# A change to a kernel

A Trainium2 kernel in raw Bass. Each change is traced through the code before it is run; then its result is given, and at the end why.

## The inputs

The reference program's inputs, by name, type and shape:

~~~text
x: float32 [2, 2048, 512]
ctx_1024: float32 [2, 77, 512]
L0_attn_W_in: float32 [1552, 512]
L0_attn_conv_w: float32 [1536, 4]
L0_attn_conv_b: float32 [1536]
L0_attn_A_param: float32 [16]
L0_attn_dt_bias: float32 [16]
L0_attn_W_out: float32 [512, 512]
L0_xattn_q_w: float32 [512, 512]
L0_xattn_q_b: float32 [512]
L0_xattn_k_w: float32 [512, 512]
L0_xattn_k_b: float32 [512]
L0_xattn_v_w: float32 [512, 512]
L0_xattn_v_b: float32 [512]
L0_xattn_o_w: float32 [512, 512]
L0_xattn_o_b: float32 [512]
L0_ffn_slot_query: float32 [1, 16, 512]
L0_ffn_d_Wq: float32 [512, 512]
L0_ffn_d_Wk: float32 [512, 512]
L0_ffn_d_Wv: float32 [512, 512]
L0_ffn_d_Wo: float32 [512, 512]
L0_ffn_d_bq: float32 [512]
L0_ffn_d_bk: float32 [512]
L0_ffn_d_bv: float32 [512]
L0_ffn_d_bo: float32 [512]
L0_ffn_c_Wq: float32 [512, 512]
L0_ffn_c_Wk: float32 [512, 512]
L0_ffn_c_Wv: float32 [512, 512]
L0_ffn_c_Wo: float32 [512, 512]
L0_ffn_c_bq: float32 [512]
L0_ffn_c_bk: float32 [512]
L0_ffn_c_bv: float32 [512]
L0_ffn_c_bo: float32 [512]
L0_ffn_e_ln_g: float32 [16, 512]
L0_ffn_e_ln_b: float32 [16, 512]
L0_ffn_e_W1: float32 [16, 512, 2048]
L0_ffn_e_b1: float32 [16, 2048]
L0_ffn_e_Wg: float32 [16, 512, 2048]
L0_ffn_e_bg: float32 [16, 2048]
L0_ffn_e_W2: float32 [16, 2048, 512]
L0_ffn_e_b2: float32 [16, 512]
~~~

## The kernel

This version passes the check below. Parts that the changes do not touch are left out, as marked.

~~~python
from contextlib import ExitStack
import concourse.bass as bass
import concourse.mybir as mybir
F32 = mybir.dt.float32
ALU = mybir.AluOpType
ACT = mybir.ActivationFunctionType
AX = mybir.AxisListType
P = 128
BATCH, SEQ, D = 2, 2048, 512
TOKENS = BATCH * SEQ
TILES = TOKENS // P
CHUNKS = SEQ // P
KC = D // P
HEADS = 16
HD = D // HEADS
HG = P // HD
GROUPS = HEADS // HG
# ... lines 18 to 21 left out
CTX = 77
SLOTS = 16
SROWS = HEADS * SLOTS
SM = SROWS // P
EXPERTS = 16
# ... lines 27 to 30 left out
UNIT = 4096
UNITS = 6
FQ = F // 4
def broadcast(ap, shape):
    return ap.broadcast_to(shape)
# ... lines 36 to 50 left out
        self.nc, self.tag, self.stack, self.arena, self.room, self.used, self.taken, self.lends = nc, tag, ExitStack(), arena, room, 0, [], lends
# ... lines 52 to 58 left out
    def sb(self, name, shape):
        size = 1
        for n in shape[1:]:
            size *= n
        if self.arena is not None and self.used + size <= self.room:
            flat = self.arena[0:shape[0], self.used:self.used + size]
            self.used += size
            return shaped(flat, shape)
        return self.stack.enter_context(self.nc.sbuf_tensor(f"{self.tag}_{name}", shape, F32))
    def banks(self, n=8):
        return [self.stack.enter_context(self.nc.psum_tensor(f"{self.tag}_bank{i}", [P, 512], F32)) for i in range(n)]
    def sem(self, name):
        self.taken.append(self.nc.alloc_semaphore(f"{self.tag}_{name}"))
        return self.taken[-1]
    def sems(self, *names):
        return {n: self.sem(n) for n in names}
    def pair(self, name):
        return [self.sem(f"{name}{i}") for i in range(2)]
# ... lines 77 to 82 stand in the diff
class Place:
    def __init__(self, space, at, end):
        self.space, self.at, self.end = space, at, end
    def sb(self, shape):
        size = 1
        for n in shape[1:]:
            size *= n
        flat = self.space[0:shape[0], self.at:self.at + size]
        self.at += size
        assert self.at <= self.end
        return shaped(flat, shape)
def shaped(flat, shape):
    names = "abcd"[:len(shape) - 1]
    dims = dict(zip(names, shape[1:]))
    return flat.rearrange(f"p ({' '.join(names)}) -> p {' '.join(names)}", **dims)
def wait_later(eng, sem, value):
    if not isinstance(value, int) or value > 0:
        eng.wait_ge(sem, value)
# ... lines 101 to 130 left out
        last = nc.scalar.activation(conv[:, m0 + i, :], bank[:, i * BT:(i + 1) * BT], ACT.Identity, bias=convb[:, m0 + i:m0 + i + 1], scale=taps[:, m0 + i, HALO:TAPS])
# ... lines 132 to 155 left out
        last = nc.gpsimd.tensor_tensor(conv, conv, product[:, k, :, :], ALU.add)
# ... lines 157 to 172 left out
def tables_stage(nc, io, hold):
    with Stage(nc, "tab", hold["arena"], PROJ0_AT, lends=True) as st:
# ... lines 175 to 189 left out
        norm = st.sb("norm", [P, HEADS, CHUNKS])
# ... lines 191 to 208 left out
        bank = [hold["score_banks"][:, i, :] for i in range(4)] + [b[:] for b in turns + proj]
# ... lines 210 to 224 left out
        with nc.Block() as block:
# ... lines 226 to 429 left out
            def _(dve):
# ... lines 431 to 443 left out
                for b in range(BATCH):
                    dve.wait_ge(s["v_ready"], b + 1)
                    nc.vector.tensor_tensor(vtok[:, b, :], bank[4 + b][0:CTX, :], vb[:], ALU.add).then_inc(s["vtok_ready"], 1)
# ... lines 447 to 468 left out
                nc.vector.tensor_tensor(norm[:], pos[:, 1, :, :], cume[:, 1, :, :], ALU.mult).then_inc(s["norm_steps"], 1)
                nc.vector.reciprocal(rate[:, 0, :, :].rearrange("p c (h g) -> p c g h", g=GROUPS), by_head(cume[:, 0, :, :])).then_inc(s["tables_done"], 1)
                dve.wait_ge(s["norm_steps"], 2)
                nc.vector.reciprocal(rnorm[:], norm[:]).then_inc(s["norm_steps"], 1)
# ... lines 473 to 487 left out
def norm_stats(nc, sem, x, stats):
    for i in range(len(x)):
        last = nc.vector.bn_stats(stats[:, i, 0:6], x[i])
    last.then_inc(sem, 1)
def norm_factors(nc, dve, sem, first, n, stats):
# ... lines 493 to 497 left out
        last = nc.vector.bn_aggr(stats[:, i, 6:8], stats[:, i, 0:6])
    last.then_inc(sem, 1)
    dve.wait_ge(sem, first + 2)
    nc.vector.tensor_tensor(var, var, stats[:, 0:n, 7:8], ALU.add).then_inc(sem, 1)
# ... lines 502 to 510 left out
        dve.wait_ge(sem, first + 7 + 3 * i)
        last = nc.vector.scalar_tensor_tensor(y, t, 1.5, y, ALU.add, ALU.mult)
        last.then_inc(sem, 1)
# ... lines 514 to 525 stand in the diff
    dve.wait_ge(sem, first + 3)
    nc.vector.tensor_scalar(y.bitcast(INT), var.bitcast(INT), 1, None, ALU.logical_shift_right).then_inc(sem, 1)
    dve.wait_ge(sem, first + 4)
# ... lines 529 to 534 left out
    dve.wait_ge(sem, first + COLUMN_STEPS)
    return nc.vector.tensor_scalar(stats[:, 0, 11:12], stats[:, 0, 6:7], y, -1.0, ALU.mult, ALU.mult)
def layernorm(nc, dve, sem, first, x, stats, out):
    norm_stats(nc, sem, x, stats)
    norm_factors(nc, dve, sem, first, len(x), stats)
    for i in range(len(x)):
        last = nc.vector.tensor_scalar(out[i], x[i], stats[:, i, 6:7], stats[:, i, 9:10], ALU.subtract, ALU.mult)
    return last
def mixer_parts(nc, io, hold, st):
# ... lines 544 to 549 left out
    yT = st.sb("yT", [P, BATCH, D])
    xr = [st.sb(f"xr{i}", [P, BATCH, D]) for i in range(2)]
    stats = [st.sb(f"stats{i}", [P, BATCH, 12]) for i in range(2)]
    x_in = [hold["z"][:, i, :, :] for i in range(2)]
    x1 = [st.sb("x1", [P, BATCH, D]), hold["x1_spare"]]
    bank, SC = hold["banks"], hold["score_banks"]
# ... lines 556 to 562 left out
    LAST = CHUNKS - 1
# ... lines 564 to 567 left out
    def load_rates(sp, c):
        wait_later(sp, s["yT_done"], 2 * (c - 1))
        for h in range(HG):
            sp.dma_start(rateT[c % 2][h * HD:(h + 1) * HD, :, :], broadcast(rate_v[c, h].unsqueeze(0), [HD, BATCH * GROUPS, P])).then_inc(rate_in[c % 2], 16)
    def load_residual(sp, c):
        wait_later(sp, s["res_done"], 2 * (c - 1))
# ... lines 574 to 596 left out
    def score(pe, c):
        at, conv = (c % 2) * P, hold["conv"][c // 2 % 2]
        wait_later(pe, s["res_done"], 2 * c)
# ... lines 600 to 645 left out
    def weigh_x(dve, c):
        dve.wait_ge(s["x_turned"], c + 1)
        wait_later(dve, s["y_done"], c)
        nc.vector.tensor_tensor(xs[:].rearrange("p (h d) -> p h d", h=HEADS), XTURN[:].rearrange("p (h d) -> p h d", h=HEADS),
                                broadcast(hold["decay"][:, c, :].unsqueeze(2), [P, HEADS, HD]), ALU.mult).then_inc(s["xs_done"], 1)
    def mask_scores(dve, c):
        dve.wait_ge(s["scores_done"], c + 1)
        for h in range(HG):
            nc.vector.tensor_tensor(scores[:, h, :, :], SCORE[h].rearrange("p (g l) -> p g l", g=GROUPS),
                                    broadcast(hold["tri"][:].unsqueeze(1), [P, GROUPS, P]), ALU.mult).then_inc(s["scores_masked"], 1)
# ... lines 656 to 662 left out
    def rate_outputs(dve, c):
        dve.wait_ge(s["y_done"], c + 1)
        dve.wait_ge(rate_in[c % 2], 16 * HG * (c // 2 + 1))
        wait_later(dve, s["out_done"], 2 * c)
        for b in range(BATCH):
            nc.vector.tensor_tensor(yT[:, b, :], Y[:], rateT[c % 2][:, b * GROUPS:(b + 1) * GROUPS, :].rearrange("p g t -> p (g t)"), ALU.mult).then_inc(s["yT_done"], 1)
    def residual(dve, c):
        u = c % 2
        dve.wait_ge(x_arrived[u], 16 * (c // 2 + 1))
        wait_later(dve, s["x1_done"], c - 1)
        for b in range(BATCH):
            dve.wait_ge(s["out_done"], 2 * c + b + 1)
            nc.vector.tensor_tensor(xr[u][:, b, :], outputs(c)[b], x_in[u][:, b, :], ALU.add).then_inc(s["res_done"], 1)
    def norm(dve, c):
        u = c % 2
        dve.wait_ge(s["res_done"], 2 * c + 2)
        wait_later(dve, s["x1_done"], c - 1)
        norm_stats(nc, s["ln_step"], [xr[u][:, b, :] for b in range(BATCH)], stats[u])
        norm_factors(nc, dve, s["ln_step"], LN_STEPS * c, BATCH, stats[u])
        nc.vector.scalar_tensor_tensor(stats[u][:, :, 11:12], stats[u][:, :, 6:7], -1.0, stats[u][:, :, 9:10], ALU.mult, ALU.mult).then_inc(s["stats_done"], 1)
    return dict(load_turned=load_turned, load_rates=load_rates, load_residual=load_residual, store=store, project=project, turn=turn, score=score,
                add_to_state=add_to_state, weigh_steps=weigh_steps, project_out=project_out, take_b=take_b, take=take, normalise=normalise,
                weigh_x=weigh_x, mask_scores=mask_scores, advance_state=advance_state, rate_outputs=rate_outputs, residual=residual, norm=norm,
                state=state, x1_stored=x1_stored, last_pair=LAST_PAIR)
# ... lines 687 to 691 left out
def fetch_half(sp, io, dst, arrived, e, unit, j):
    kind, half = unit // 2, unit % 2
    if kind < 2:
        src = (io["e_W1"], io["e_Wg"])[kind].rearrange("e (p k) f -> e p (k f)", p=P)[e, :, half * UNIT + j * HALF:half * UNIT + (j + 1) * HALF]
    else:
        src = io["e_W2"].rearrange("e (q p s) n -> e q p (s n)", q=4, p=P)[e, 2 * half + j, :, :]
    sp.dma_start(dst, src).then_inc(arrived, 16)
def fetch_unit(sp, io, dst, arrived, e, unit):
    kind, half = unit // 2, unit % 2
# ... lines 701 to 713 left out
        first = mixer_parts(nc, io, hold, mt)
# ... lines 715 to 718 left out
def cross_rows(nc, io, hold, ring, ring_in, st, first, slots, combine):
    wq, wo, qbias = hold["q_w"], hold["o_w"], hold["qbias"]
    space = hold["space"]
# ... lines 722 to 731 left out
    rden = c.sb([P, HEADS])
    d = Place(space, hold["rows_at"], hold["rows_at"] + 2048)
    yT = d.sb([P, KC, P])
    x1b = [d.sb([P, D]) for i in range(2)]
    xr = d.sb([P, D])
    d = Place(space, hold["tiles_at"], SPACE - 238 - GROUPS)
    x2T = [d.sb([P, KC, P]) for i in range(2)]
    x2 = [d.sb([P, D]) for i in range(2)]
    sp_pr = d.sb([P, SM, P])
# ... lines 741 to 746 stand in the diff
    scores = SC[:, :, 0:HG * CTX].rearrange("p i (h s) -> p i h s", s=CTX)
    probs = pr[:].rearrange("p (i h) s -> p i h s", i=HG)
    s = st.sems("ob_in", "zeros", "mix_turned", "x1T_done", "q_done", "qT_done", "sc_done", "masked", "top_done", "shifted", "exp_done",
                "den_done", "rden_done", "normed", "pr_turned", "prT_done", "av_done", "yT_done", "o_done", "x1b_done",
                "res_done", "ln_step", "stats_done", "x2_done", "x2_turned", "x2T_done", "slot_sc", "slot_step", "slot_shift", "slot_alpha", "slot_exp", "slot_sum",
                "slot_turned", "sp_prT_done", "z_done", "z_added")
    x1_in, x2_stored, x2T_stored = st.pair("x1_in"), st.pair("x2_stored"), st.pair("x2T_stored")
    LAST = TILES - 1
    def load(sp, t, u):
        wait_later(sp, s["mix_turned"], t - 1)
        wait_later(sp, s["x1b_done"], t - 1)
        sp.dma_start(x1[u][:], io["x1"][bass.ds(t * P, P), :]).then_inc(x1_in[u], 16)
    def store_x2(sp, t, u):
        sp.wait_ge(s["x2_done"], t + 1 if not at_end(t) else TILES + 1)
        sp.dma_start(io["x2"][bass.ds(t * P, P), :], x2[u][:]).then_inc(x2_stored[u], 16)
    def store_x2T(sp, t, u):
        sp.wait_ge(s["x2T_done"], t + 1 if not at_end(t) else TILES + 1)
        sp.dma_start(io["x2T"][bass.ds(t * P, P), :], x2T[u][:].rearrange("p k t -> p (k t)")).then_inc(x2T_stored[u], 16)
# ... lines 765 to 782 left out
    def score(pe, t, b):
        pe.wait_ge(s["qT_done"], t + 1)
        if isinstance(t, int) and t == 0:
            pe.wait_ge(mix["scores_masked"], HG * CHUNKS)
        wait_later(pe, s["prT_done"], HG * t)
        for g in range(GROUPS):
            for h in range(HG):
                r = slice(h * HD, (h + 1) * HD)
# ... lines 791 to 797 stand in the diff
            last.then_inc(s["pr_turned"], 1)
    def weigh_values(pe, t, b):
        pe.wait_ge(s["qT_done"], min(t + 2, TILES) if isinstance(t, int) else t + 2)
        for g in range(GROUPS):
            pe.wait_ge(s["prT_done"], GROUPS * t + g + 1)
            for i in range(HG):
                h, r = g * HG + i, i * HD
                last = nc.tensor.matmul(AV[r:r + HD, g * P:(g + 1) * P], hold["v"][:, b, h * HD:(h + 1) * HD], prT[:, h, :],
                                        start=True, stop=True)
        last.then_inc(s["av_done"], 1)
    def project_out(pe, t):
        pe.wait_ge(s["yT_done"], t + 1)
        if isinstance(t, int) and t == 0:
            pe.wait_ge(mix["res_done"], BATCH * CHUNKS)
        if at_end(t):
            pe.wait_ge(s["x2T_done"], t - 1)
# ... lines 814 to 819 stand in the diff
    def at_end(t):
        return isinstance(t, int) and t == LAST
    def late(t):
        return isinstance(t, int) and t == LAST - 1
    def turned_bank(t):
        return SC[:, 2, :] if late(t) else TO[:]
    def slot_bank(t):
        return AV if at_end(t) else SLOT
    def alpha_of(t):
        return last_alpha if at_end(t) else alpha
    def turn_x2(pe, t, u):
        pe.wait_ge(s["x2_done"], t + 1)
# ... lines 832 to 837 left out
    def turn_last_x2(pe):
        pe.wait_ge(s["x2_done"], TILES + 1)
        pe.wait_ge(s["x2T_done"], LAST)
        for k in range(KC):
            last = nc.tensor.transpose(SC[:, 3 - k // 2, (k % 2) * P:(k % 2 + 1) * P], x2[1][:, k * P:(k + 1) * P], hold["ident"][:])
# ... lines 843 to 849 stand in the diff
                                        start=(k == 0), stop=(k == KC - 1))
        last.then_inc(s["slot_sc"], 1)
    def turn_slots(pe, t):
        pe.wait_ge(s["slot_exp"], t + 1)
# ... lines 854 to 857 left out
    def weigh_tokens(pe, t, u):
        pe.wait_ge(s["sp_prT_done"], t + 1)
        for m, to in enumerate((TOK, TO)):
            if m == 0:
                pe.wait_ge(s["x1T_done"], min(t + 4, TILES) if isinstance(t, int) else t + 4)
            else:
                pe.wait_ge(s["res_done"], min(t + 2, TILES) if isinstance(t, int) else t + 2)
# ... lines 865 to 874 left out
    def take_x2T(act, t, u, half):
        act.wait_ge(s["x2_turned"], t + 1)
        wait_later(act, s["slot_sc"], t - 1)
        wait_later(act, x2T_stored[u], 16 * half)
# ... lines 879 to 882 left out
    def slot_exponents(act, t):
# ... lines 884 to 892 left out
        last.then_inc(s["slot_exp"], 1)
    def take_probsT(act, t):
        wait_later(act, s["av_done"], t)
        for g in range(GROUPS):
            act.wait_ge(s["pr_turned"], GROUPS * t + g + 1)
            nc.scalar.activation(prT[:, g * HG:(g + 1) * HG, :].rearrange("p h t -> p (h t)"), SC[0:CTX, g, :], ACT.Copy).then_inc(s["prT_done"], 1)
    def scale_rows(act, t, u, half):
        act.wait_ge(s["stats_done"], t + 1)
        wait_later(act, x2_stored[u], 16 * half)
        wait_later(act, s["z_done"], 2 * t - 2)
        cols = slice(0, D) if not at_end(t) else slice(0, 2 * P)
        nc.scalar.activation(x2[u][:, cols], xr[:, cols], ACT.Identity, bias=stats[:, 0, 11:12], scale=stats[:, 0, 9:10]).then_inc(s["x2_done"], 1)
    LATE_HALF = slice(2 * P, 4 * P)
    def scale_last_half(dve):
        dve.wait_ge(s["stats_done"], TILES)
        dve.wait_ge(x2_stored[1], 16 * (TILES // 2 - 1))
        dve.wait_ge(s["z_done"], 2 * LAST - 2)
        nc.vector.tensor_scalar(x2[1][:, LATE_HALF], xr[:, LATE_HALF], stats[:, 0, 6:7], stats[:, 0, 9:10], ALU.subtract, ALU.mult).then_inc(s["x2_done"], 1)
    def take_last_x2T(dve):
        dve.wait_ge(s["x2_turned"], TILES)
        dve.wait_ge(s["slot_sc"], LAST - 1)
        dve.wait_ge(x2T_stored[1], 16 * (TILES // 2 - 1))
# ... lines 915 to 919 left out
    def take_yT(act, t):
        act.wait_ge(s["av_done"], t + 1)
        wait_later(act, s["o_done"], t)
        nc.scalar.activation(yT[:].rearrange("p k t -> p (k t)"), AV[:], ACT.Copy).then_inc(s["yT_done"], 1)
    def take_scores(dve, t, causal):
        src = scores
        dve.wait_ge(s["sc_done"], t + 1)
        wait_later(dve, s["pr_turned"], HG * t)
        if causal:
            nc.vector.tensor_tensor(probs, src, broadcast(hold["mask"][:].unsqueeze(1).unsqueeze(2), [P, HG, GROUPS, CTX]), ALU.add).then_inc(s["masked"], 1)
            src = probs
            dve.wait_ge(s["masked"], 1 if t == 0 else 2)
        nc.vector.tensor_reduce(top[:].rearrange("p (i h) -> p i h", i=HG), src, AX.X, ALU.max).then_inc(s["top_done"], 1)
# ... lines 933 to 940 left out
    def slot_maxima(dve, t, b):
        st_top = hold["top"][:, b, :]
        dve.wait_ge(s["slot_sc"], t + 1)
        wait_later(dve, s["slot_exp"], t)
        first = 3 * t
        nc.vector.tensor_reduce(tile_top[:], slot_bank(t)[:, 0:SROWS].rearrange("p (m t) -> p m t", m=SM), AX.X, ALU.max).then_inc(s["slot_step"], 1)
        dve.wait_ge(s["slot_step"], first + 1)
        nc.vector.scalar_tensor_tensor(tile_top[:], tile_top[:], SCALE, hold["kbias"][:], ALU.mult, ALU.add).then_inc(s["slot_step"], 1)
        dve.wait_ge(s["slot_step"], first + 2)
        nc.vector.tensor_tensor(new_top[:], st_top, tile_top[:], ALU.max).then_inc(s["slot_step"], 1)
        dve.wait_ge(s["slot_step"], first + 3)
        nc.vector.tensor_tensor(drop[:], st_top, new_top[:], ALU.subtract)
        nc.vector.tensor_tensor(shift[:], hold["kbias"][:], new_top[:], ALU.subtract).then_inc(s["slot_shift"], 1)
        dve.wait_ge(s["slot_shift"], t + 1)
        nc.vector.tensor_copy(st_top, new_top[:])
    def denominators(dve, t):
# ... lines 957 to 959 left out
        wait_later(dve, s["normed"], t)
        nc.vector.reciprocal(rden[:], den[:]).then_inc(s["rden_done"], 1)
    def slot_sums(dve, t, b):
        st_sum = hold["sum"][:, b, :]
        dve.wait_ge(s["slot_exp"], t + 1)
# ... lines 965 to 967 left out
    def add_token(dve, t, b, m):
        z = hold["z"][:, b, m, :]
        dve.wait_ge(s["z_done"], 2 * t + m + 1)
        nc.vector.scalar_tensor_tensor(z, z, alpha_of(t)[:, m:m + 1], (TOK, TO)[m][:], ALU.mult, ALU.add).then_inc(s["z_added"], 1)
# ... lines 972 to 976 left out
    def residual(dve, t, u):
        dve.wait_ge(s["o_done"], t + 1)
        dve.wait_ge(s["x1b_done"], t + 1)
        wait_later(dve, s["x2_done"], t)
        nc.vector.tensor_tensor(xr[:], TO[:], x1b[u][:], ALU.add).then_inc(s["res_done"], 1)
# ... lines 982 to 1005 stand in the diff
            for t in ts:
                body(t, t % 2, t // 2, lambda d, t=t: (t + d) // CHUNKS)
# ... lines 1008 to 1022 left out
    with nc.Block() as block:
        @block.sync
        def _(sp):
# ... lines 1026 to 1028 left out
            for c in range(CHUNKS):
# ... lines 1030 to 1041 left out
                if c == END - 1:
# ... lines 1043 to 1047 left out
                    sp.dma_start(ob[:], broadcast(io["o_b"].rearrange("(o n) -> o n", o=1), [P, D])).then_inc(s["ob_in"], 16)
            def step(t, u, half, seq):
# ... lines 1050 to 1056 left out
                if isinstance(t, int) and t == LAST - 1:
                    slots["fetch_extra"](sp, 0)
                    sp.wait_ge(s["q_done"], TILES)
                    sp.wait_ge(s["x1b_done"], TILES)
                    slots["fetch_extra"](sp, 1)
            tiles(sp, step)
            sp.wait_ge(s["av_done"], TILES)
            slots["fetch_rows"](sp)
            slots["fetch_extra"](sp, 2)
            sp.wait_ge(s["res_done"], TILES)
# ... lines 1067 to 1072 stand in the diff
        def _(pe):
            pe.wait_ge(mix["zeros"], 1)
            for c in range(END):
# ... lines 1076 to 1190 left out
        def _(dve):
# ... lines 1192 to 1222 left out
            def step(t, u, half, seq):
                if before(t, 2):
                    add_tokens(dve, t - 2, seq(-2))
                if ahead(t, 1) and before(t, 1):
                    take_queries(dve, t + 1)
                if isinstance(t, int) and t == 1:
                    first["norm"](dve, END)
                if isinstance(t, int) and t == LAST - 1:
                    slots["invert_sums"](dve, 0)
# ... lines 1232 to 1242 stand in the diff
                    take_scores(dve, t + 1, isinstance(t, int) and (t + 1) % CHUNKS == 0)
                if before(t, 1):
# ... lines 1245 to 1252 stand in the diff
                norm(dve, t)
            tiles(dve, step)
            slot_maxima(dve, LAST, 1)
            add_tokens(dve, LAST - 1, 1)
            slot_sums(dve, LAST, 1)
            dve.wait_ge(s["slot_sum"], 2 * TILES)
            slots["invert_sums"](dve, 1)
            dve.wait_ge(s["slot_alpha"], TILES)
            dve.wait_ge(s["z_added"], 2 * LAST)
            slots["divide_earlier"](dve, last_alpha)
            for m in range(SM):
# ... lines 1264 to 1269 stand in the diff
        def _(pool):
            nc.gpsimd.memset(first["state"][:], 0.0).then_inc(mix["zeros"], 1)
            for q in range(NP, MAIN + 1):
# ... lines 1273 to 1277 left out
            def step(t, u, half, seq):
                if ahead(t, 1):
                    add_bias(pool, t + 1, 1 - u, half + u)
                    normalise(pool, t + 1)
                if isinstance(t, int) and t == 0:
                    pool.wait_ge(mix["res_done"], BATCH * CHUNKS)
# ... lines 1284 to 1290 stand in the diff
                pool.wait_ge(x2_stored[u], 16 * TILES // 2)
                pool.wait_ge(x2T_stored[u], 16 * TILES // 2)
            slots["clear"](pool)
            combine["shift"](pool)
def expert_parts(nc, io, hold, ring, ring_in, st):
    dwv, dwo, space = hold["dwv"], hold["dwo"], hold["space"]
    d = Place(space, D_AT, hold["rows_at"])
    znT = d.sb([P, KC, BATCH, SROWS])
    extra = [[space[:, at + j * HALF:at + (j + 1) * HALF] for j in range(2)] for at in (A_AT, B_AT, C_AT)]
# ... lines 1300 to 1303 left out
    aoT = d.sb([P, GROUPS, BATCH, SLOTS])
# ... lines 1305 to 1309 left out
    d = Place(space, hold["rows_at"], SPACE - 238 - GROUPS)
    pick = d.sb([P, EXPERTS, ROWS])
# ... lines 1312 to 1322 stand in the diff
    dbv, cbk, cbv, cbq = (d.sb([P, GROUPS]) for i in range(4))
    rsum = d.sb([P, BATCH, SM])
    keep = d.sb([P, SM])
    stats = d.sb([P, 16])
    rows = shaped(up[:], [P, 4, P])
    slot, dbo, ln_g, ln_b = (rows[:, i, :] for i in range(4))
# ... lines 1329 to 1338 left out
    TO, AV, TOK, SLOT = hold["banks"]
    bank = hold["all_banks"] = [hold["score_banks"][:, i, :] for i in range(4)] + [AV, SLOT, TOK, TO]
    AO, WO = bank[5], bank[1]
    slot_w_in = hold["slot_w_in"]
    s = st.sems("dbv_in", "rows_in", "small_w_in", "kv_w_in", "cwq_in", "cwo_in", "zeros", "consts", "rsum_done", "zn_done", "shares_done",
                "znT_done", "znT_last", "slots_pe", "aoT_act", "rows_dve", "o_step", "ln_step", "hm_done", "up_done", "silu_done", "gu_done",
# ... lines 1345 to 1348 left out
    Y4_DONE, OT_DONE, V4_OUT, KBD_DONE, VBD_DONE = 1, 2, 3, 4, 5
    K4_OUT, M2_OUT, KB_OUT = 1, 1 + KC, 2 + KC
# ... lines 1351 to 1356 stand in the diff
    def slot_of(unit, e):
        return ring_turn(UNITS * e + unit) % UNITS if isinstance(e, int) else (unit + UNITS - EXTRA) % UNITS
    def uses(unit, e):
        if isinstance(e, int):
            return ring_turn(UNITS * e + unit) // UNITS
        return e - 1 if unit < EXTRA else e
    def unit_of(pe, e, unit):
        i = extra_of(unit, e)
        if i is not None:
# ... lines 1366 to 1371 stand in the diff
            last.then_inc(unit_used[slot_of(unit, e)], 1)
    def wait_done(eng, e):
        if not isinstance(e, int) or e > 0:
            eng.wait_ge(unit_used[slot_of(UNITS - 1, e - 1)], uses(UNITS - 1, e - 1) + 1)
    def expert(pe, e, u, half):
        first = isinstance(e, int) and e == 0
# ... lines 1378 to 1407 left out
        for half in range(2):
            weights = unit_of(pe, e, 4 + half)
            if final and half == 1:
                for i in range(4):
                    down(weights, 2, i)
                for part in range(2):
                    pe.wait_ge(last_in[part], 16)
# ... lines 1415 to 1421 left out
    def masked(dve, e, u):
        wait_later(dve, s["up_done"], 2 * e - 2)
        nc.vector.tensor_tensor(hm[u][:], hT[:], broadcast(pick[:, bass.ds(e, 1), :], [P, KC, ROWS]), ALU.mult)
        nc.vector.tensor_tensor(pm[u][:], quarter[:], broadcast(pick[:, bass.ds(e, 1), :], [P, 4, ROWS]), ALU.mult).then_inc(s["hm_done"], 1)
# ... lines 1426 to 1437 left out
    def experts(eng, body):
        for e in range(EXTRA_AT[-1] // UNITS + 1):
            body(e, e % 2, e // 2)
        with eng.Fori(EXTRA_AT[-1] // UNITS // 2 + 1, EXPERTS // 2 - 1) as i:
# ... lines 1442 to 1444 left out
            body(e, e % 2, e // 2)
    def fetch_extra(sp, unit):
# ... lines 1447 to 1452 stand in the diff
        sp.dma_start(b2, io["slot_rows"][:, 4, :]).then_inc(s["rows_in"], 16)
    def fetch_biases(sp):
        for w, src in ((0, io["e_b1"]), (1, io["e_bg"])):
            sp.dma_start(bias[0:4 * EXPERTS, w, :], src.rearrange("e (q f) -> (e q) f", q=4)).then_inc(s["rows_in"], 16)
    def stream(sp):
# ... lines 1458 to 1466 left out
        def step(e, u, half):
            for unit in range(UNITS):
                if isinstance(e, int) and (extra_of(unit, e) is not None or ring_turn(UNITS * e + unit) < UNITS):
                    continue
                slot = slot_of(unit, e)
                sp.wait_ge(unit_used[slot], uses(unit, e))
                if isinstance(e, int) and e == EXPERTS - 1 and unit == UNITS - 1:
                    fetch_half(sp, io, ring[:, slot, 0:HALF], ring_in[slot], e, unit, 0)
                    src = io["e_W2"].rearrange("e (q p s) n -> e q p (s n)", q=4, p=P)[e, 3, :, :]
# ... lines 1476 to 1484 stand in the diff
            sp.dma_start(dst[:], src.rearrange(layout, p=P)).then_inc(sem, 16)
        combine_weights(cwk, io["c_Wk"], "(p k) n -> p k n", s["kv_w_in"])
        combine_weights(cwv, io["c_Wv"], "(p k) n -> p k n", s["kv_w_in"])
        combine_weights(cwqT, io["c_WqT"], "(k p) n -> p k n", s["cwq_in"])
        sp.wait_ge(unit_used[slot_of(0, EXPERTS - 1)], uses(0, EXPERTS - 1) + 1)
# ... lines 1490 to 1493 left out
    def wait_ring(sp):
        sp.wait_ge(unit_used[slot_of(1, EXPERTS - 1)], uses(1, EXPERTS - 1) + 1)
    def spread_bias(pool):
        pool.wait_ge(s["dbv_in"], 16)
        nc.gpsimd.tensor_copy(dbvb[:], broadcast(dbv[:].unsqueeze(2), [P, GROUPS, ROWS])).then_inc(s["zeros"], 1)
    def constants(pool):
        nc.gpsimd.memset(pick[:], 0.0).then_inc(s["zeros"], 1)
# ... lines 1501 to 1505 left out
        nc.gpsimd.affine_select(out=q4, in_=q4, compare_op=ALU.not_equal, fill=1.0, base=0,
                                pattern=[[-1, 4], [0, BATCH], [-4, SLOTS]], channel_multiplier=1).then_inc(s["consts"], 1)
        p4 = pick[:].rearrange("p e (b r) -> p e b r", b=BATCH)
        nc.gpsimd.affine_select(out=p4, in_=p4, compare_op=ALU.not_equal, fill=1.0, base=0,
                                pattern=[[1, EXPERTS], [0, BATCH], [-1, SLOTS]], channel_multiplier=0).then_inc(s["consts"], 1)
# ... lines 1511 to 1517 left out
    def clear(pool):
        pool.wait_ge(s["small_w_in"], 4 * 16)
        nc.gpsimd.tensor_copy(cbqb[:], broadcast(cbq[:].unsqueeze(2), [P, GROUPS, P])).then_inc(s["zeros"], 1)
# ... lines 1521 to 1534 left out
        half = HG * SLOTS
# ... lines 1536 to 1553 left out
    def multiply(pe):
# ... lines 1555 to 1562 left out
        for i in range(2):
            keep_busy(pe, 4)
            pe.wait_ge(s["ln_step"], (2, 4)[i])
            if i == 0:
                pe.wait_ge(s["consts"], 10)
            nc.tensor.matmul(bank[7][:, i:i + 1], even[:].rearrange("p q r -> p (q r)"), stats[:, (6, 9)[i]:(7, 10)[i]], start=True, stop=True).then_inc(s["slots_pe"], 1)
# ... lines 1569 to 1607 left out
        half = HG * SLOTS
# ... lines 1609 to 1659 left out
    def normalise(dve):
        INT = mybir.dt.int32
        mean, var, off, spread, half, y, t, middle = (stats[:, i:i + 1] for i in (6, 7, 8, 9, 10, 11, 12, 13))
        dve.wait_ge(s["rows_in"], 4 * 16)
        nc.vector.tensor_tensor(slot, slot, dbo, ALU.add).then_inc(s["o_step"], 1)
# ... lines 1665 to 1673 left out
        nc.vector.tensor_tensor(o[:], WO[:, 0:P], slot, ALU.add).then_inc(s["ln_step"], 1)
        dve.wait_ge(s["ln_step"], 1)
        nc.vector.bn_stats(stats[:, 0:6], o[:]).then_inc(s["o_step"], 1)
        dve.wait_ge(s["o_step"], 2)
        nc.vector.bn_aggr(stats[:, 6:8], stats[:, 0:6]).then_inc(s["ln_step"], 1)
        dve.wait_ge(s["slots_pe"], AVERAGED + 1)
        nc.vector.tensor_tensor(off, mean, bank[7][:, 0:1], ALU.subtract).then_inc(s["ln_step"], 1)
        nc.vector.tensor_copy(middle, bank[7][:, 0:1]).then_inc(s["o_step"], 1)
        dve.wait_ge(s["ln_step"], 3)
        nc.vector.scalar_tensor_tensor(spread, off, off, var, ALU.mult, ALU.add).then_inc(s["ln_step"], 1)
# ... lines 1684 to 1687 left out
        nc.vector.tensor_scalar(t, bank[7][:, 1:2], EPS, None, ALU.add).then_inc(s["ln_step"], 1)
        dve.wait_ge(s["ln_step"], 5)
        nc.vector.tensor_scalar(y.bitcast(INT), t.bitcast(INT), 1, None, ALU.logical_shift_right).then_inc(s["ln_step"], 1)
        dve.wait_ge(s["ln_step"], 6)
        nc.vector.tensor_scalar(y.bitcast(INT), y.bitcast(INT), -1.0, float(MAGIC), ALU.mult, ALU.add).then_inc(s["ln_step"], 1)
        for i in range(3):
            dve.wait_ge(s["ln_step"], 7 + 2 * i)
            nc.vector.tensor_scalar(t, y, y, half, ALU.mult, ALU.mult).then_inc(s["ln_step"], 1)
            dve.wait_ge(s["ln_step"], 8 + 2 * i)
            nc.vector.tensor_scalar(y, t, 1.5, y, ALU.add, ALU.mult).then_inc(s["ln_step"], 1)
        dve.wait_ge(s["ln_step"], 13)
# ... lines 1699 to 1703 left out
        nc.vector.tensor_tensor(hm[0][:], turned.rearrange("p (k r) -> p k r", k=KC), broadcast(pick[:, 0:1, :], [P, KC, ROWS]), ALU.mult).then_inc(s["hm_done"], 1)
# ... lines 1705 to 1720 left out
        for src, dst, bias_, ready in ((bank[4], kbd, cbk, K_DONE), (bank[5], vbd, cbv, V_DONE)):
            dve.wait_ge(s["tail_pe"], ready)
            for hh in range(HG):
                r = slice(hh * HD, (hh + 1) * HD)
                last = nc.vector.tensor_tensor(dst[r, :, :, hh, :], src[r, 0:GROUPS * ROWS].rearrange("p (g b q) -> p g b q", g=GROUPS, b=BATCH),
                                               broadcast(bias_[r, :].unsqueeze(2).unsqueeze(3), [HD, GROUPS, BATCH, SLOTS]), ALU.add)
            last.then_inc(s["tail_dve"], 1)
    def take_values(dve, b):
        for i in range(b * SM, (b + 1) * SM):
# ... lines 1730 to 1736 stand in the diff
                tail_act=s["tail_act"], tail_dve=s["tail_dve"], vo_out=s["vo_out"], counts=(M2_OUT, KB_OUT, VBD_DONE))
T2 = 2
def fetch_turned(sp, io, hold, i, u):
    sp.dma_start(hold["x2T"][u][:].rearrange("p t k n -> p t (k n)"),
                 io["x2T"].rearrange("(t p) n -> p t n", p=P)[:, bass.ds(i * T2, T2), :]).then_inc(hold["x2T_in"][u], 16)
# ... lines 1742 to 1748 stand in the diff
    sc = [room.sb([P, T2, SROWS]) for i in range(2)]
    pr = [room.sb([P, T2, SROWS]) for i in range(2)]
    top = [room.sb([P, T2 * HEADS]) for i in range(2)]
    den = room.sb([P, T2 * HEADS])
    rden = [room.sb([P, T2 * HEADS]) for i in range(2)]
    prT = [room.sb([P, T2, SM, P]) for i in range(2)]
    xr = [room.sb([P, T2, D]) for i in range(2)]
    stats = [room.sb([P, T2, 12]) for i in range(2)]
    out = [room.sb([P, T2, D]) for i in range(2)]
    bank = hold["all_banks"]
    SCORES, TURNED, OUT = (bank[4], bank[5]), (bank[2], bank[3]), ((bank[7], bank[6]), (bank[0], bank[1]))
    s = st.sems("sc_done", "sc_out", "top_done", "shifted", "exp_done", "den_done", "rden_done", "normed", "pr_turned", "prT_done",
# ... lines 1761 to 1763 left out
    LAST = STEPS - 1
# ... lines 1765 to 1769 left out
    def load_tokens(sp, i, u):
        wait_later(sp, s["res_done"], i - 1)
# ... lines 1772 to 1783 left out
    def turn(pe, i, u):
        pe.wait_ge(s["normed"], i + 1)
# ... lines 1786 to 1791 left out
    def at_end(i):
        return isinstance(i, int) and i >= LAST - 1
    def add_tokens(pe, i, u):
        pe.wait_ge(s["last_tokens"], 2 * 16)
        pe.wait_ge(s["res_done"], i - 1)
# ... lines 1797 to 1800 left out
    def project_out(pe, i, u, b):
# ... lines 1802 to 1804 left out
        wait_later(pe, s["res_done"], i - 1)
        for j in range(T2):
            for m in range(SM):
                last = nc.tensor.matmul(OUT[u][j][:], prT[u][:, j, m, :], hold["vo"][:, b, m, :], start=(m == 0 and not at_end(i)), stop=(m == SM - 1))
            last.then_inc(s["o_done"], 1)
    def take_scores(dve, i, u, b):
# ... lines 1811 to 1816 left out
        nc.vector.tensor_reduce(top[u][:], sc[u][:].rearrange("p t (h q) -> p (t h) q", q=SLOTS), AX.X, ALU.max).then_inc(s["top_done"], 1)
    def denominators(dve, i, u):
        dve.wait_ge(s["exp_done"], i + 1)
        nc.vector.tensor_reduce(den[:], pr[u][:].rearrange("p t (h q) -> p (t h) q", q=SLOTS), AX.X, ALU.add).then_inc(s["den_done"], 1)
        dve.wait_ge(s["den_done"], i + 1)
        wait_later(dve, s["normed"], i - 1)
        nc.vector.reciprocal(rden[u][:], den[:]).then_inc(s["rden_done"], 1)
    def residual(dve, i, u, half):
        wait_later(dve, s["out_done"], i - 1)
        if at_end(i):
            for j in range(T2):
                dve.wait_ge(s["o_done"], T2 * i + j + 1)
                last = nc.vector.bn_stats(stats[u][:, j, 0:6], sums(i, u, j))
            last.then_inc(s["ln_step"], 1)
            return
        dve.wait_ge(x2_in[u], 16 * (half + 1))
        for j in range(T2):
            dve.wait_ge(s["o_done"], T2 * i + j + 1)
            last = nc.vector.tensor_tensor(xr[u][:, j, :], OUT[u][j][:], x2[u][:, j, :], ALU.add)
        last.then_inc(s["res_done"], 1)
        dve.wait_ge(s["res_done"], i + 1)
        norm_stats(nc, s["ln_step"], [xr[u][:, j, :] for j in range(T2)], stats[u])
    def factors(dve, i, u):
        norm_factors(nc, dve, s["ln_step"], LN_STEPS * i, T2, stats[u])
        nc.vector.scalar_tensor_tensor(stats[u][:, :, 11:12], stats[u][:, :, 6:7], -1.0, stats[u][:, :, 9:10], ALU.mult, ALU.mult).then_inc(s["stats_done"], 1)
# ... lines 1842 to 1971 left out
    return dict(feed=feed, start=start, multiply=multiply, activate=activate, normalise=normalise_all, shift=shift)
def decoder_layer(nc, io):
    with Stage(nc, "all") as keep:
        ring = keep.sb("ring", [P, UNITS, UNIT])
        ring_in = [nc.alloc_semaphore(f"ring_in{i}") for i in range(UNITS)]
        hold = dict(
# ... lines 1978 to 1986 left out
            space=keep.sb("space", [P, SPACE]),
            slot_w_in=nc.alloc_semaphore("slot_w_in"),
        )
        space = hold["space"]
# ... lines 1991 to 2039 left out
def kernel(**inputs):
# ... lines 2041 to 2050 left out
    slot = np.asarray(inputs["L0_ffn_slot_query"]).reshape(SLOTS, D)
# ... lines 2052 to 2061 left out
    io = {name: nc.dram_tensor(f"in_{name}", a.shape, F32, kind="ExternalInput").ap() for name, a in arrays.items()}
# ... lines 2063 to 2070 left out
~~~

## The check

Each version is built for the chip and then run in the instruction-level simulator with its race detector on. The run must end, and the outputs must be finite and agree with the reference within bounds. A version can fail by a data race, a semaphore race, a deadlock, NaN or inf, wrong values, a read of memory that it has not written, or a refusal by the build. The simulator fills memory that was never written with NaN and refuses most reads of bytes that still belong to an earlier tile.

## Change 1, to the kernel above

~~~diff
--- before.py
+++ after.py
@@ -77,6 +77,7 @@
 ROWS = BATCH * SLOTS
 EXTRA_AT = (3, 7, 10, 14, 18)
 EXTRA = len(EXTRA_AT)
+HALF_AT = 8
 HALF = UNIT // 2
 A_AT, B_AT, C_AT, D_AT = 0, UNIT, 2 * UNIT, 3 * UNIT
 SPACE = 3 * UNIT + 9664
@@ -514,12 +515,14 @@
     dve.wait_ge(sem, first + LN_STEPS)
 COLUMN_STEPS = 11
 def norm_column(nc, dve, sem, first, x, stats):
+    nc.vector.bn_stats(stats[:, 0, 0:6], x).then_inc(sem, 1)
+    return column_factors(nc, dve, sem, first, stats[:, 0, 0:6], stats)
+def column_factors(nc, dve, sem, first, parts, stats):
     var, y, t, half = stats[:, 0, 8:9], stats[:, 0, 9:10], stats[:, 0, 10:11], stats[:, 0, 12:13]
     INT = mybir.dt.int32
-    nc.vector.bn_stats(stats[:, 0, 0:6], x).then_inc(sem, 1)
     dve.wait_ge(sem, first + 1)
     nc.vector.memset(var, EPS)
-    nc.vector.bn_aggr(stats[:, 0, 6:8], stats[:, 0, 0:6]).then_inc(sem, 1)
+    nc.vector.bn_aggr(stats[:, 0, 6:8], parts).then_inc(sem, 1)
     dve.wait_ge(sem, first + 2)
     nc.vector.tensor_scalar(var, var, stats[:, 0, 7:8], None, ALU.add)
     nc.vector.tensor_scalar(half, stats[:, 0, 7:8], EPS, -0.5, ALU.add, ALU.mult).then_inc(sem, 1)
@@ -741,6 +744,7 @@
     sp_prT = d.sb([P, SROWS])
     d = Place(space, SPACE - 100, SPACE)
     stats = d.sb([P, 1, 13])
+    last_stats = d.sb([P, 12])
     tile_top, new_top, drop, shift, alpha, last_alpha, tile_sum = (d.sb([P, SM]) for i in range(7))
     SC, (TO, AV, TOK, SLOT) = hold["score_banks"], hold["banks"]
     mix = hold["mix"]
@@ -791,7 +795,7 @@
                 last = nc.tensor.matmul(SC[:, h, g * CTX:(g + 1) * CTX], qT[r, g, :], hold["k"][r, b, g, :], start=True, stop=True)
         last.then_inc(s["sc_done"], 1)
     def turn_probs(pe, t):
-        pe.wait_ge(s["normed"], t + 1 if not at_end(t) else TILES + 1)
+        pe.wait_ge(s["normed"], t + 1)
         for g in range(GROUPS):
             for h in range(HG):
                 last = nc.tensor.transpose(SC[0:CTX, g, h * P:(h + 1) * P], pr[:, h * GROUPS + g, :], hold["ident"][:])
@@ -814,6 +818,12 @@
             pe.wait_ge(s["z_added"], 2 * (t - 1))
         else:
             wait_later(pe, s["x2T_done"], t)
+        if at_end(t):
+            for j, bank in enumerate((TO, AV)):
+                for k in range(KC):
+                    last = nc.tensor.matmul(bank[:, 0:2 * P], yT[:, k, :], wo[:, k, 2 * j * P:2 * (j + 1) * P], start=(k == 0), stop=(k == KC - 1))
+                last.then_inc(s["o_done"], 1)
+            return
         for k in range(KC):
             last = nc.tensor.matmul(TO[:], yT[:, k, :], wo[:, k, :], start=(k == 0), stop=(k == KC - 1))
         last.then_inc(s["o_done"], 1)
@@ -843,7 +853,8 @@
         last.then_inc(s["x2_turned"], 1)
     def slot_scores(pe, t, u):
         pe.wait_ge(s["x2T_done"], t + 1 if not at_end(t) else TILES + 1)
-        wait_later(pe, s["slot_exp"], t)
+        if not at_end(t):
+            wait_later(pe, s["slot_exp"], t)
         for m in range(SM):
             for k in range(KC):
                 last = nc.tensor.matmul(slot_bank(t)[:, m * P:(m + 1) * P], hold["m1"][:, k, m * P:(m + 1) * P], x2T[u][:, k, :],
@@ -982,24 +993,24 @@
     def norm(dve, t):
         dve.wait_ge(s["res_done"], t + 1)
         norm_column(nc, dve, s["ln_step"], COLUMN_STEPS * t, xr[:], stats).then_inc(s["stats_done"], 1)
+    def norm_last(dve, u):
+        first = COLUMN_STEPS * LAST
+        dve.wait_ge(s["x1b_done"], TILES)
+        dve.wait_ge(s["x2_done"], LAST)
+        dve.wait_ge(s["ln_step"], first)
+        for j, (bank, done) in enumerate(((TO, s["ln_step"]), (AV, s["res_done"]))):
+            cols = slice(2 * j * P, 2 * (j + 1) * P)
+            dve.wait_ge(s["o_done"], TILES + j)
+            nc.vector.tensor_tensor(xr[:, cols], bank[:, 0:2 * P], x1b[u][:, cols], ALU.add).then_inc(done, 1)
+            dve.wait_ge(done, first + 1 if j == 0 else TILES)
+            nc.vector.bn_stats(last_stats[:, 6 * j:6 * j + 6], xr[:, cols]).then_inc(s["ln_step"], 1)
+        column_factors(nc, dve, s["ln_step"], first + 2, last_stats[:], stats).then_inc(s["stats_done"], 1)
     def add_bias(pool, t, u, half):
         pool.wait_ge(x1_in[u], 16 * (half + 1))
         wait_later(pool, s["res_done"], t - 1)
         nc.gpsimd.tensor_tensor(x1b[u][:], x1[u][:], ob[:], ALU.add).then_inc(s["x1b_done"], 1)
-    def group_half(half):
-        g = slice(2 * half, 2 * half + 2)
-        part = probs[:, :, g, :]
-        return part, broadcast(rden[:].rearrange("p (i h) -> p i h", i=HG)[:, :, g].unsqueeze(3), [P, HG, 2, CTX])
-    def normalise_half(dve):
-        dve.wait_ge(s["rden_done"], TILES)
-        part, factors = group_half(1)
-        nc.vector.tensor_tensor(part, part, factors, ALU.mult).then_inc(s["normed"], 1)
     def normalise(pool, t):
         pool.wait_ge(s["rden_done"], t + 1)
-        if at_end(t):
-            part, factors = group_half(0)
-            nc.gpsimd.tensor_tensor(part, part, factors, ALU.mult).then_inc(s["normed"], 1)
-            return
         nc.gpsimd.tensor_tensor(pr[:], pr[:], broadcast(rden[:].unsqueeze(2), [P, HEADS, CTX]), ALU.mult).then_inc(s["normed"], 1)
     def tiles(eng, body):
         def alone(*ts):
@@ -1067,6 +1078,10 @@
             slots["fetch_biases"](sp)
             store_x2(sp, LAST, 1)
             store_x2T(sp, LAST, 1)
+            sp.wait_ge(s["slot_sc"], TILES)
+            for u in range(2):
+                sp.wait_ge(x2T_stored[u], 16 * TILES // 2)
+            slots["fetch_half_unit"](sp)
             slots["stream"](sp)
             combine["feed"](sp, slots)
         @block.tensor
@@ -1232,11 +1247,10 @@
                     for m in range(SM):
                         slots["divide_tokens"](dve, 0, m)
                 if at_end(t):
-                    residual(dve, t, u)
-                    norm(dve, t)
+                    norm_last(dve, u)
                     scale_last_half(dve)
+                    slot_maxima(dve, t - 1, seq(-1))
                     take_last_x2T(dve)
-                    slot_maxima(dve, t - 1, seq(-1))
                     slot_sums(dve, t - 1, seq(-1))
                     return
                 if ahead(t, 1):
@@ -1245,8 +1259,6 @@
                     slot_maxima(dve, t - 1, seq(-1))
                 if ahead(t, 1):
                     denominators(dve, t + 1)
-                if isinstance(t, int) and t == LAST - 1:
-                    normalise_half(dve)
                 if before(t, 1):
                     slot_sums(dve, t - 1, seq(-1))
                 residual(dve, t, u)
@@ -1264,6 +1276,8 @@
                 dve.wait_ge(s["z_done"], 2 * LAST + m + 1)
                 slots["add_last"](dve, m, (TOK, TO)[m][:])
             slots["take_last_tokens"](dve)
+            for u in range(2):
+                dve.wait_ge(x2_stored[u], 16 * TILES // 2)
             slots["normalise"](dve)
             combine["normalise"](dve, slots)
         @block.gpsimd
@@ -1284,7 +1298,7 @@
                     nc.gpsimd.memset(hold["z"][:], 0.0).then_inc(s["zeros"], 1)
             tiles(pool, step)
             slots["spread_bias"](pool)
-            pool.wait_ge(s["o_done"], TILES)
+            pool.wait_ge(s["o_done"], TILES + 1)
             slots["constants"](pool)
             pool.wait_ge(s["z_done"], 2 * TILES)
             for u in range(2):
@@ -1312,11 +1326,12 @@
     bias = d.sb([P, 2, FQ])
     hm = [d.sb([P, KC, ROWS]) for i in range(2)]
     pm = [d.sb([P, 4, ROWS]) for i in range(2)]
+    half_unit = d.sb([P, HALF])
     gu = d.sb([P, FQ])
     guT = d.sb([P, 4, P])
-    cbo = d.sb([P, D])
     cbqb = d.sb([P, GROUPS, P])
-    hold["kb2"] = d.sb([P, BATCH, GROUPS, HG * SLOTS])
+    cbo = space[:, C_AT - D:C_AT]
+    hold["kb2"] = shaped(pick[:].rearrange("p e r -> p (e r)"), [P, BATCH, GROUPS, HG * SLOTS])
     d = Place(space, SPACE - 238, SPACE - 100)
     even = d.sb([P, 4, ROWS])
     d = Place(space, SPACE - 72, SPACE)
@@ -1351,6 +1366,7 @@
     unit_used = [st.sem(f"unit_used{i}") for i in range(UNITS)]
     last_in = st.pair("last_in")
     extra_in = [st.sem(f"extra_in{i}") for i in range(EXTRA)]
+    half_in = st.sem("half_in")
     def extra_of(unit, e):
         n = UNITS * e + unit if isinstance(e, int) else None
         return EXTRA_AT.index(n) if n in EXTRA_AT else None
@@ -1366,6 +1382,9 @@
             pe.wait_ge(extra_in[i], 16 if i < 3 else 2 * 16)
             return extra[i]
         pe.wait_ge(ring_in[slot_of(unit, e)], 16 * (uses(unit, e) + 1))
+        if isinstance(e, int) and UNITS * e + unit == HALF_AT:
+            pe.wait_ge(half_in, 16)
+            return [half_unit, ring[:, slot_of(unit, e), HALF:]]
         return [ring[:, slot_of(unit, e), j * HALF:(j + 1) * HALF] for j in range(2)]
     def release(last, e, unit):
         if extra_of(unit, e) is None:
@@ -1447,6 +1466,8 @@
         fetch_unit(sp, io, space[:, (A_AT, B_AT, C_AT)[unit]:(A_AT, B_AT, C_AT)[unit] + UNIT], extra_in[unit], EXTRA_AT[unit] // UNITS, EXTRA_AT[unit] % UNITS)
     def fetch_extra_half(sp, i, j):
         fetch_half(sp, io, extra[i][j], extra_in[i], EXTRA_AT[i] // UNITS, EXTRA_AT[i] % UNITS, j)
+    def fetch_half_unit(sp):
+        fetch_half(sp, io, half_unit[:], half_in, HALF_AT // UNITS, HALF_AT % UNITS, 0)
     def fetch_rows(sp):
         sp.dma_start(dbv[:], io["d_bv"]).then_inc(s["dbv_in"], 16)
         sp.dma_start(rows, io["slot_rows"][:, 0:4, :]).then_inc(s["rows_in"], 16)
@@ -1476,9 +1497,12 @@
                     for part in range(2):
                         at = part * HALF // 2
                         sp.dma_start(ring[:, slot, HALF + at:HALF + at + HALF // 2], src[:, at:at + HALF // 2]).then_inc(last_in[part], 16)
+                elif isinstance(e, int) and UNITS * e + unit == HALF_AT:
+                    fetch_half(sp, io, ring[:, slot, HALF:], ring_in[slot], e, unit, 1)
                 else:
                     fetch_unit(sp, io, ring[:, slot, :], ring_in[slot], e, unit)
-            if isinstance(e, int) and e == 1:
+            if isinstance(e, int) and e == 3:
+                wait_done(sp, 2)
                 sp.dma_start(cbo[:], broadcast(io["c_bo"].rearrange("(o n) -> o n", o=1), [P, D])).then_inc(s["small_w_in"], 16)
         experts(sp, step)
         def combine_weights(dst, src, layout, sem):
@@ -1730,7 +1754,7 @@
             dve.wait_ge(s["tail_pe"], VO_DONE + i + 1)
             nc.vector.scalar_tensor_tensor(hold["vo"][:, b, i % SM, :], cbo[:], 1.0 / HEADS, bank[VO_BANKS[i]][:],
                                            ALU.mult, ALU.add).then_inc(s["vo_out"], 1)
-    return dict(wait_ring=wait_ring, fetch_extra=fetch_extra, fetch_rows=fetch_rows, fetch_biases=fetch_biases, stream=stream, spread_bias=spread_bias, constants=constants,
+    return dict(fetch_half_unit=fetch_half_unit, wait_ring=wait_ring, fetch_extra=fetch_extra, fetch_rows=fetch_rows, fetch_biases=fetch_biases, stream=stream, spread_bias=spread_bias, constants=constants,
                 clear=clear, turn_tokens=turn_tokens, output_bias=output_bias, multiply=multiply, value_outputs=value_outputs,
                 take_tokens=take_tokens, activate=activate_all, invert_sums=invert_sums, divide_tokens=divide_tokens, divide_earlier=divide_earlier,
                 add_last=add_last, take_last_tokens=take_last_tokens, normalise=normalise, take_values=take_values, keep_busy=keep_busy,
@@ -1742,7 +1766,7 @@
 def fetch_tokens(sp, io, hold, i, u):
     sp.dma_start(hold["x2"][u][:], io["x2"].rearrange("(t p) n -> p t n", p=P)[:, bass.ds(i * T2, T2), :]).then_inc(hold["x2_in"][u], 16)
 def combine_parts(nc, io, hold, st):
-    room = Place(hold["space"], A_AT, C_AT)
+    room = Place(hold["space"], A_AT, C_AT - D)
     STEPS = TILES // T2
     PER_SEQ = STEPS // BATCH
     x2T, x2, x2T_in, x2_in = hold["x2T"], hold["x2"], hold["x2T_in"], hold["x2_in"]
~~~

### Trace

1. Hunks in order.
- `HALF_AT = 8`: the ring unit n = 8 (e = 1, unit 2).
- `norm_column` is split; `column_factors` takes `parts`.
- Cross rows: `last_stats = d.sb([P, 12])` goes in the Place at `SPACE - 100`, after `stats`.
- `turn_probs` waits for `normed` t + 1 at every t; `normalise_half` goes.
- `project_out` at LAST writes two halves, into TO and AV, with two `o_done`.
- `slot_scores` drops the `slot_exp` wait at LAST.
- `norm_last` is new: `ln_step`, `res_done`, `o_done`, `xr`, `last_stats`.
- sync: waits, then `fetch_half_unit`.
- DVE: `norm_last`, and `slot_maxima(t - 1)` ahead of `take_last_x2T`; `x2_stored` waits before `normalise`.
- pool: `o_done` TILES + 1.
- Experts: `half_unit`, `cbo` at `C_AT - D`, `kb2` over `pick`, `half_in`, the split fetch of unit 8, `cbo` fetched at e == 3.
- Combine: the room ends at `C_AT - D`.

2. `norm_last` counts. Eleven increments per tile give first = 11*31 = 341. The TO add makes 342, and `dve.wait_ge(done, first + 1)` asks 342. bn_stats makes 343. The AV add makes `res_done` 32 = TILES, and the second bn_stats makes 344. `column_factors(first + 2 = 343)` waits for 344. The counts meet. Both adds have one PSUM input and one SBUF input, which the Trainium skill's PSUM page allows for VectorE.

3. Banks at LAST. AV was read by `take_yT`, which increments `yT_done`; `project_out` waits `yT_done` t + 1 before writing AV. `norm_last` waits `o_done` 32, then 33, one per bank. The later write of AV by `slot_scores(LAST)` waits `x2T_done` TILES + 1, which follows the norm and so the read of AV. The dropped `slot_exp` wait protected SLOT, and `slot_bank(LAST)` is AV. Closed.

4. Does moving `slot_maxima(30)` ahead of `take_last_x2T` make a cycle? It needs `slot_sc` 31, from `slot_scores(30)`, which needs `x2T_done` 31, the count of tile 30. If PE places `turn_last_x2` first, that needs `x2_done` TILES + 1, whose late half comes from `scale_last_half`, issued before `slot_maxima`. The printed waits form no cycle; the PE step order is left out.

5. Removing the halved normalisation: `normalise` now covers all of `pr` at every t and gives one `normed` each, so 32 = LAST + 1 is reached. `denominators` waits `normed` t, consistent with this.

6. Unit 8. Units 3 and 7 are extras, so if `ring_turn` counts the non-extra units, n = 8 is turn 6: slot 0, use 1, and not skipped by `ring_turn(...) < UNITS`. `fetch_half(..., ring[:, slot, HALF:], ring_in[slot], e, unit, 1)` gives 16, matching the `16 * (uses + 1)` wait. j = 0 arrives in `half_unit` under `half_in` 16, which `unit_of` waits for. The returned list keeps halves 0 and 1 in order.

7. `half_unit` against the cross tiles. Its exact offset rests on left-out lines. The fetch waits `slot_sc` TILES and both `x2T_stored` at 256 (16 stores each), so every read of `x2T`, and through `x2T_done` the reads of `xr`, `x1b` and `yT`, comes before it. The Place total cannot be formed.

8. Combine room in words: sc 1024, pr 1024, top 64, den 32, rden 64, prT 1024, xr 2048, stats 48, out 2048. The sum is 7376, or 29504 bytes. The room is 8192 - 512 = 7680 words, or 30720 bytes. It fits, clear of `cbo`.

9. `cbo` at the tail of B_AT's unit. Extra 1 is n = 7, in e = 1. `wait_done(sp, 2)` waits for the last unit of e = 1, so that read is over. Extras 3 and 4 and the combine weights are placed in left-out lines. `kb2` over `pick` is 512 words on 512; its writer is left out.

10. The small Place. Before: `stats` 13 plus seven `[P, SM]` of 2 words each, 27 words from SPACE - 100, ending at SPACE - 73. The experts' column area starts with `d = Place(space, SPACE - 72, SPACE)`, directly followed by `dbv, cbk, cbv, cbq = (d.sb([P, GROUPS]) for i in range(4))`. The old layout is disjoint from it by one word.
After, with offsets from SPACE - 100: `stats` 0-12, `last_stats` 13-24, `tile_top` 25-26, `new_top` 27-28, `drop` 29-30, `shift` 31-32, `alpha` 33-34, `last_alpha` 35-36, `tile_sum` 37-38. The sum is 39 words.
GROUPS = 16/4 = 4, so `dbv` is 28-31, `cbk` 32-35, `cbv` 36-39. The Place assertion does not object, since 39 < 100. `dbv` covers the second word of `new_top`, both of `drop` and the first of `shift`.

11. Does any wait keep the `dbv` load away from the last uses of those columns? On sync, after the tiles: `sp.wait_ge(s["av_done"], TILES)`, then `slots["fetch_rows"](sp)`, whose first line is `sp.dma_start(dbv[:], io["d_bv"]).then_inc(s["dbv_in"], 16)`. `av_done` 32 comes from `weigh_values(LAST)`, ahead of `take_yT`, `project_out` and `norm_last` for that tile.
On DVE, `slot_maxima(LAST)` waits `slot_sc` TILES, which follows all of those, and then writes `new_top`, `drop` and `shift`. `slot_maxima(30)` also stands after `norm_last` in DVE order. Neither waits on `dbv_in`, and the DMA waits on no slot semaphore. The sync waits added for `half_unit` stand after this DMA.

12. Could an order exist by another path? `norm_last` needs `o_done`, which needs `yT_done` and so `av_done`; that puts the DVE writes after the same event that frees the DMA to issue, with no edge to its completion. The only printed wait on `dbv_in` is `spread_bias` on the pool queue, after its tiles, and none of the waits of `slot_maxima(30)` depends on it. The writes of `slot_maxima(30)` and the load are unordered. If the load lands first, the DVE overwrites the bias that `spread_bias` copies; if it lands late, `drop` and `shift` are damaged.

13. Weighing. The semaphore arithmetic, the banks and the combine room close. The 12 added columns push the slot statistics into `dbv` on every schedule, and the detector should report the DMA write of `dbv` against the DVE accesses to `new_top`, `drop` or `shift`. That is met before any output can be compared. A build refusal over the unseen Place total is the lesser chance. The forecast is a data race.

Verdict before the run: it fails with a data race (chance of passing: 4 in 100).

### Result

The version failed with a data race.

~~~text
RaceCondition: Single-core race (core 0)
WRITE(all_space) without proper synchronization with prior op READ(all_space) which is Pool instruction #133, but this WRITE is only synchronized with Pool instructions through #132.
Prior Instruction I-11229 :  PL TensorCopy wait:S[exp_dbv_in]>=16 out=[dt.float32@all_space_set+15904:[[21952, 128], [1, 128]]] in=[dt.float32@all_space_set+21880:[[21952, 128], [1, 4], [0, 32]]]  update:S[exp_zeros]++1
Current Instruction I-9985 : DVE TensorTensor wait:S[crs_slot_step]>=92 out=[dt.float32@all_space_set+21879:[[21952, 128], [1, 2]]] in=[dt.float32@all_top_set+2:[[4, 128], [1, 2]], dt.float32@all_space_set+21877:[[21952, 128], [1, 2]]] op=AluOpType.max  update:S[crs_slot_step]++1
~~~

## Trying a fix

Step 10 found this. The message shows `slot_maxima(30)` (`slot_step` 92 = 3*30 + 2) writing `new_top` at 21879-21880, while Pool's `spread_bias` reads `dbv` from 21880 = SPACE - 72. The 12 words of `last_stats` cause the overlap.

~~~diff
--- before.py
+++ after.py
@@ -745,5 +745,4 @@
     d = Place(space, SPACE - 100, SPACE)
     stats = d.sb([P, 1, 13])
-    last_stats = d.sb([P, 12])
     tile_top, new_top, drop, shift, alpha, last_alpha, tile_sum = (d.sb([P, SM]) for i in range(7))
     SC, (TO, AV, TOK, SLOT) = hold["score_banks"], hold["banks"]
@@ -996,4 +995,7 @@
     def norm_last(dve, u):
         first = COLUMN_STEPS * LAST
+        last_stats = x2[u][:, 2 * P:2 * P + 12]
+        dve.wait_ge(x2_stored[u], 16 * (TILES // 2 - 1))
+        dve.wait_ge(s["z_done"], 2 * LAST - 2)
         dve.wait_ge(s["x1b_done"], TILES)
         dve.wait_ge(s["x2_done"], LAST)
~~~

The small Place returns to 27 words, clear of `dbv`. The partial statistics borrow twelve columns of `x2[1]` that `scale_last_half` overwrites after the aggregate. Its waits, `x2_stored` 240 and `z_done` 60, now also precede the borrowing, so tile 29's store and reads are over. Neither needs `norm_last`, so a deadlock is unlikely. The main risk is a second race hidden by the first, likely around `half_unit` or `kb2`, whose neighbours are left out. Chance of passing: 70 in 100.

The patched version passed the check.

The run confirms that the reported race is gone and the check passes; the patched version was not run on a chip. The patch cures the fault, since `last_stats` no longer moves the slot columns. It gives up some freedom: the halved statistics now wait for tile 29's store, which `scale_last_half` awaited only later. The two added waits were not tested apart from the move. That no read of tile 29's `x2[1]` remains after them rests partly on left-out lines of `weigh_tokens` and `turn_x2`; `scale_last_half` already uses the same two waits before it writes those columns.

## Why change 1 failed

The `[P, SM]` columns and `dbv` share one space by hand-counted offsets, and two users of a word, at least one of which writes it, need an order between them. Before the change no such wait was needed: the cross columns ended where a free word still stood before `dbv`. `spread_bias` waits for `dbv_in` and `slot_maxima(30)` for its own chain, so once the words met, nothing ordered these two.

The overlap is in the code, and the Trainium skill's architecture page calls unsynchronised access to one memory a real hazard: a chip could copy maxima as bias, or lose maxima to the load (not run).

The trace in hindsight. Steps 10 to 12 decided it: the 39-word sum, the place of `dbv` within it, and `dbv_in` awaited only by `spread_bias` among the printed lines. Recounted, these hold, as do 341 to 344 and the 7376-word room.

Step 13 misses the pair: "the detector should report the DMA write of `dbv`". The message pairs the Pool read in `spread_bias` with the DVE write of `new_top`; step 12 had named that read.

Steps 4, 6, 7 and 9 rested partly on left-out lines (PE order, `ring_turn`, the `half_unit` offset, the writer of `kb2`). The patched version passes with those places unchanged, which settles them for the simulator only.

To carry over. When a buffer is added ahead of others in a hand-placed region, add up the new end offset and compare it with every other Place over the same space, since `assert self.at <= self.end` checks only the end of its own region; then look for a wait between the users of shared words.
